# A change to a kernel

A Trainium2 kernel in raw Bass. Each change is traced through the code before it is run; then its result is given, and at the end why.

## The inputs

The reference program's inputs, by name, type and shape:

~~~text
x: float32 [8, 256, 256]
ctx_1024: float32 [8, 256, 256]
mask_1x1xSxS2_ik0: int32 [1, 1, 256, 256]
L0_xattn_Wq: float32 [256, 256]
L0_xattn_bq: float32 [256]
L0_xattn_Wk: float32 [256, 256]
L0_xattn_bk: float32 [256]
L0_xattn_Wv: float32 [256, 256]
L0_xattn_bv: float32 [256]
L0_xattn_Wo: float32 [256, 256]
L0_xattn_bo: float32 [256]
L0_ffn_gate_w: float32 [256, 8]
L0_ffn_w1: float32 [8, 256, 512]
L0_ffn_b1: float32 [8, 512]
L0_ffn_ln1_g: float32 [8, 512]
L0_ffn_ln1_b: float32 [8, 512]
L0_ffn_w2: float32 [8, 512, 256]
L0_ffn_b2: float32 [8, 256]
L0_ffn_ln_g: float32 [256]
L0_ffn_ln_b: float32 [256]
L1_xattn_Wq: float32 [256, 256]
L1_xattn_Wk: float32 [256, 256]
L1_xattn_Wv: float32 [256, 256]
L1_xattn_Wu: float32 [256, 256]
L1_xattn_bu: float32 [256]
L1_ffn_wg: float32 [32, 256]
L1_ffn_w1: float32 [32, 256, 256]
L1_ffn_w2: float32 [32, 256, 256]
L1_ffn_w3: float32 [32, 256, 256]
L1_ffn_sw1: float32 [256, 256]
L1_ffn_sw2: float32 [256, 256]
L1_ffn_sw3: float32 [256, 256]
~~~

## The kernel

This version passes the check below. Parts that the changes do not touch are left out, as marked.

~~~python
import numpy as np
import concourse.bass as bass
from concourse import mybir
from contextlib import ExitStack
fp32 = mybir.dt.float32
fp32r = mybir.dt.float32r
bf16 = mybir.dt.bfloat16
int32 = mybir.dt.int32
ALU = mybir.AluOpType
ACT = mybir.ActivationFunctionType
AX = mybir.AxisListType
P = 128
B, S, D = 8, 256, 256
N = B * S
NT = N // P
TB = S // P
KT = D // P
# ... lines 18 to 28 stand in the diff
TILES0 = N * K0 // P + E0 - 1 + 1
E1, K1, H1 = 32, 4, 256
# ... lines 31 to 33 left out
CAP = int(1.25 * N * K1 / E1)
SLOTS1 = E1 * CAP
SLOT_TILES = [(s, min(P, CAP - s)) for s in range(0, CAP, P)]
class Program:
# ... lines 38 to 45 left out
    def sem(self, name):
        if name not in self.sems:
            self.sems[name] = self.stack.enter_context(self.nc.semaphore(name))
        return self.sems[name]
    def pool_dma_sem(self, name):
        return self.lasting.enter_context(self.nc.semaphore(name))
    def renew_semaphores(self):
        sems = list(self.sems.values())
        def clear(engine, n):
            for sem in sems[n::5]:
                engine.sem_clear(sem)
# ... lines 57 to 74 left out
    def sb(self, name, shape, dtype):
        size = int(np.prod(shape[1:])) * (2 if dtype == bf16 else 4)
        at = self.top
        self.top = (at + size + 31) // 32 * 32
        assert self.top <= self.limit, (name, self.top)
# ... lines 80 to 87 stand in the diff
    c["x"] = p.sb("x_res", [P, NT, D], fp32)
# ... lines 89 to 97 stand in the diff
    c["mask_qk"] = p.sb("mask_qk", [P, TB, S], bf16)
    c["mask_kq"] = p.sb("mask_kq", [P, TB, S], bf16)
    c["minus_half"] = p.sb("minus_half", [P, NT], fp32)
    c["zero_row"] = p.sb("zero_row", [P, D], fp32)
# ... lines 102 to 114 stand in the diff
            nc.gpsimd.memset(c["ident"][:], 0.0).then_inc(ident_zero, 1)
            nc.gpsimd.memset(c["identb"][:], 0.0).then_inc(ident_zero, 1)
            nc.gpsimd.memset(c["zero_row"][:], 0.0).then_inc(made, 1)
            pool.wait_ge(ident_zero, 2)
            for n in ("ident", "identb"):
# ... lines 120 to 126 left out
class KeysAndValues:
    STORES = 3 * 16
    def __init__(self, p, c, l):
# ... lines 130 to 132 left out
        self.kk = [p.sb(f"k_parts{l}{u}", [P, 2, KT, S], fp32r) for u in (0, 1)]
        self.vv = [p.sb(f"v_ones{l}{u}", [P, TB, H, HV], fp32) for u in (0, 1)]
# ... lines 135 to 142 stand in the diff
        self.emptied = p.sem(f"kv_emptied{l}")
        self.stored = [p.sem(f"kv_stored{l}{u}") for u in (0, 1)]
# ... lines 145 to 147 left out
    def begin_act(self, act):
        for u in (0, 1):
            act.sem_inc(self.stored[u], self.STORES)
    def begin_dve(self, dve):
        for u in (0, 1):
            self.nc.vector.memset(self.vv[u][:, :, :, DH:DH + 1], 1.0).then_inc(self.ones, 1)
            self.nc.vector.memset(self.vv[u][:, :, :, DH + 1:HV], 0.0).then_inc(self.ones, 1)
# ... lines 155 to 157 left out
        sp.wait_ge(self.projected, b * 2 + 2)
        sp.dma_start(self.ctx[u][:], self.d["ctx"][bass.ds(b, 1)].rearrange("o p k t -> p (o k) t")).then_inc(self.ctx_loaded[u], 16)
# ... lines 160 to 169 stand in the diff
    def project(self, pe, b, u):
        nc, c, l, ctx = self.nc, self.c, self.l, self.ctx[u]
        pe.wait_ge(self.ctx_loaded[u], use_of(b, u) * 16 + 16)
# ... lines 173 to 179 left out
        for t in range(TB):
            for k in range(KT):
                last = nc.tensor.matmul(self.ps_v[u][:, t], ctx[:, k, t * P:(t + 1) * P], c[f"wv{l}"][:, k],
                                        start=k == 0, stop=k == KT - 1)
        last.then_inc(self.projected, 1)
    def high(self, act, b, u):
        nc, c = self.nc, self.c
        act.wait_ge(self.stored[u], (use_of(b, u) + 1) * self.STORES)
# ... lines 188 to 194 left out
    def low(self, dve, b, u):
        nc, c = self.nc, self.c
        dve.wait_ge(self.stored[u], (use_of(b, u) + 1) * self.STORES)
# ... lines 198 to 201 left out
                ins = nc.vector.scalar_tensor_tensor(self.kk[u][:, 1, m], self.ps_k[u][:, m], c["bk0"][:, m:m + 1],
                                                     high, ALU.add, ALU.subtract)
# ... lines 204 to 207 left out
        for t in range(TB):
            heads = self.ps_v[u][:, t].rearrange("p (h e) -> p h e", h=H)
            if self.l == 0:
                ins = nc.vector.tensor_tensor(self.vv[u][:, t, :, 0:DH], heads,
                                              c["bv0"][:].rearrange("p (h e) -> p h e", h=H), ALU.add)
            else:
                ins = nc.vector.tensor_copy(self.vv[u][:, t, :, 0:DH], heads)
        ins.then_inc(self.emptied, 1)
class Queries:
    def __init__(self, p, c, l):
        nc = self.nc = p.nc
        self.c, self.l, self.X = c, l, c["x"]
# ... lines 220 to 223 left out
        self.xnt = [p.sb(f"xnt{l}{u}", [P, KT, S], fp32) for u in (0, 1)]
        self.qq = [p.sb(f"q_parts{l}{u}", [P, 2, KT, S], fp32r) for u in (0, 1)]
# ... lines 226 to 232 stand in the diff
        self.q_done, self.q_high, self.q_low = p.sem(f"q_done{l}"), p.sem(f"q_high{l}"), p.sem(f"q_low{l}")
        self.stored = [p.sem(f"q_stored{l}{u}") for u in (0, 1)]
# ... lines 235 to 260 left out
                ins = nc.vector.scalar_tensor_tensor(self.qq[u][:, 1, m], self.ps_q[u][:, m], self.c["bq0"][:, m:m + 1],
                                                     high, ALU.add, ALU.subtract)
# ... lines 263 to 270 left out
    def begin_act(self, act):
        act.sem_inc(self.xt_copied, 2)
        for u in (0, 1):
            act.sem_inc(self.stored[u], 32)
# ... lines 275 to 290 left out
    def copy(self, act, b, u):
        act.wait_ge(self.xt_done, b + 3)
        act.wait_ge(self.q_done, b + 1)
        self.nc.scalar.activation(self.xnt[u][:], self.ps_t[u][:], ACT.Copy).then_inc(self.xt_copied, 1)
    def high(self, act, b, u):
        nc = self.nc
        act.wait_ge(self.q_done, b + 3)
        act.wait_ge(self.stored[u], use_of(b, u) * 32 + 32)
        for m in range(KT):
            if self.l == 0:
                ins = nc.scalar.activation(self.qq[u][:, 0, m], self.ps_q[u][:, m], ACT.Identity, bias=self.c["bq0"][:, m:m + 1])
            else:
                ins = nc.scalar.activation(self.qq[u][:, 0, m], self.ps_q[u][:, m], ACT.Copy)
        ins.then_inc(self.q_high, 1)
# ... lines 305 to 311 stand in the diff
            sp.wait_ge(self.stored[u], (B // 2 + 1) * 32)
def on(engine, step):
    return lambda b, u: step(engine, b, u)
def first_projections(p, c):
# ... lines 316 to 321 stand in the diff
    x_stats = p.sem("x_stats_done")
# ... lines 323 to 328 stand in the diff
        @block.gpsimd
        def _(pool):
            q.invert(pool, 1, range(NT))
        @block.tensor
# ... lines 333 to 353 stand in the diff
            kv.begin_dve(dve)
            q.begin_dve(dve)
            dve.wait_ge(c["x_loaded"], 16)
            for t in range(NT):
# ... lines 358 to 365 stand in the diff
            in_steps(dve, B, [(0, on(dve, q.norm)), (0, on(dve, kv.low)), (2, on(dve, q.low))])
# ... lines 367 to 386 stand in the diff
    O = p.sb(f"attn{l}", [P, TB, D], fp32)
# ... lines 388 to 400 stand in the diff
    scored = p.sem(f"scored{l}")
# ... lines 402 to 423 stand in the diff
    def exists(b, ahead):
        return not isinstance(b, int) or 0 <= b + ahead < B
    def each_batch(engine, f):
        f(0, 0)
        f(1, 1)
        with engine.Fori(0, B // 2 - 2) as i:
# ... lines 430 to 433 left out
    with nc.Block() as block:
        @block.gpsimd
        def _(pool):
            nc.gpsimd.memset(QS[0][32:64].bitcast(fp32), 0.0).then_inc(first_set, 1)
            nc.gpsimd.memset(QS[0][ROW_PAD:STACK].bitcast(fp32), 0.0).then_inc(first_set, 1)
            nc.gpsimd.memset(KS[0][ROW_PAD:STACK].bitcast(fp32), 1.0).then_inc(first_set, 1)
            nc.gpsimd.memset(QS[1][32:64].bitcast(fp32), 0.0).then_inc(stacks_set, 1)
            nc.gpsimd.memset(QS[1][ROW_PAD:STACK].bitcast(fp32), 0.0).then_inc(stacks_set, 1)
            nc.gpsimd.memset(KS[1][32:64].bitcast(fp32), 0.0).then_inc(stacks_set, 1)
            nc.gpsimd.memset(KS[1][ROW_PAD:STACK].bitcast(fp32), 1.0).then_inc(stacks_set, 1)
# ... lines 444 to 446 left out
            def batch(b, u):
# ... lines 448 to 453 left out
                if exists(b, -1):
# ... lines 455 to 457 left out
                if exists(b, -2) and l == 1:
# ... lines 459 to 465 left out
                pool.wait_ge(R.xn_kept, B + 2)
# ... lines 467 to 502 stand in the diff
            if fill:
                sp.wait_ge(c["filled"], B * c["FILLS"] * 16)
        @block.tensor
        def _(pe):
            pe.sem_inc(mixed, 2 * H)
            pe.sem_inc(vt_turned, 2)
            def score(b, u, n):
# ... lines 510 to 545 stand in the diff
                    pe.wait_ge(o_scaled, b + 1)
                    pe.wait_ge(x_added, b + 1)
                for qt in range(TB):
                    last = nc.tensor.transpose(ps_o[:, qt, g * P:(g + 1) * P], VT[:, g % 2, qt * P:(qt + 1) * P], c["ident"][:])
                last.then_inc(vt_turned, 1)
# ... lines 551 to 557 stand in the diff
                                                   c["ident"][:])
                last.then_inc(o_turned, 1)
            def project(b):
                pe.wait_ge(ot_copied, b + 1)
                for t in range(TB):
                    for k in range(KT):
                        last = nc.tensor.matmul(ps_y[:, t], OT[:, k, t * P:(t + 1) * P], c[f"wo{l}"][:, k],
# ... lines 565 to 595 stand in the diff
                            turn_mixed(b - 1, G - 1)
                        if h == TURN_O:
                            if exists(b, -2):
                                pe.wait_ge(R.exp_done, b * TB)
# ... lines 600 to 609 stand in the diff
            pe.wait_ge(R.exp_done, B * TB)
            turn_o(B - 1)
            project(B - 1)
            R.count(pe, B - 2, ps_m)
            R.turn(pe, B - 1, 1, ps_m)
            R.logits(pe, B - 1, ps_m)
            pe.wait_ge(R.exp_done, (B + 1) * TB)
            R.count(pe, B - 1, ps_m)
        @block.vector
        def _(dve):
            dve.sem_inc(reduced, 2)
            dve.sem_inc(o_scaled, 1)
# ... lines 622 to 638 stand in the diff
                nc.vector.reciprocal(RINV[:], sums[:, :, :, DH]).then_inc(rinv_done, 1)
            def normalise(b, t):
                dve.wait_ge(rinv_done, b + 1)
                ins = nc.vector.tensor_tensor(O[:, t].rearrange("p (h e) -> p h e", h=H), sums[:, t, :, 0:DH],
                                              RINV[:, t].unsqueeze(2).broadcast_to([P, H, DH]), ALU.mult)
                if t == TB - 1:
                    ins.then_inc(o_scaled, 1)
            def add(b):
                dve.wait_ge(bias_added, b * TB + TB)
                dve.wait_ge(y_done, b + 1)
                at = X[:, bass.ds(b * TB, TB), :]
# ... lines 650 to 652 left out
                R.stats(dve, b, t)
# ... lines 654 to 668 stand in the diff
                                R.choose(dve, b - 2, parts.pop(0))
                    for part in parts:
                        R.choose(dve, b - 2, part)
                    if exists(b, -1):
                        if h == NORMALISE:
                            invert(b - 1)
                        if h > NORMALISE and h - NORMALISE <= TB:
                            normalise(b - 1, h - NORMALISE - 1)
                        if h == ADD:
                            add(b - 1)
                        if h > ADD and h - ADD <= TB:
                            stats(b - 1, h - ADD - 1)
                        if h == R_NORM - 1:
# ... lines 682 to 707 left out
        def _(act):
            act.sem_inc(probs_done, 2)
            act.sem_inc(vt_copied, 1)
            R.begin_act(act)
            def copy_mixed(b, g):
                act.wait_ge(mixed, b * H + (g + 1) * HQ + 2 * H)
                act.wait_ge(vt_turned, b * G + g + 1)
                nc.scalar.activation(VT[:, g % 2], ps_v[:, 0:S], ACT.Copy).then_inc(vt_copied, 1)
            def copy_o(b):
                act.wait_ge(o_turned, b + 1)
                nc.scalar.activation(OT[:].rearrange("p k t -> p (k t)"), ps_m[:], ACT.Copy).then_inc(ot_copied, 1)
            def batch(b, u):
                for h in range(H):
# ... lines 721 to 728 stand in the diff
                    if exists(b, -2):
                        if h == R_COPY:
                            R.copy_turned(act, b - 2, ps_m)
                        if h == R_EXP:
                            R.exp(act, b - 2, ps_m)
                    if h == COPY_O and exists(b, -1):
                        copy_o(b - 1)
            each_batch(act, batch)
            copy_mixed(B - 1, G - 1)
            R.copy_turned(act, B - 2, ps_m)
            R.exp(act, B - 2, ps_m)
            copy_o(B - 1)
            R.copy_turned(act, B - 1, ps_m)
            R.exp(act, B - 1, ps_m)
    psum.close()
def in_steps(engine, n, stages, unroll=2):
    most = max(lag for lag, _ in stages)
    first = (most + unroll - 1) // unroll
    last = n // unroll
# ... lines 748 to 762 left out
    c["before"] = p.sb("before", [P, P], bf16)
# ... lines 764 to 789 left out
class Routing:
    def __init__(self, p, c, l, E, K):
        nc = p.nc
        self.nc, self.c, self.l, self.E, self.K = nc, c, l, E, K
        self.X = c["x"]
# ... lines 795 to 849 left out
        self.places_read = p.sem(f"m{l}_places_read")
        self.slots_done = p.sem(f"m{l}_slots_done")
        self.STEPS = 13 if l == 0 else 26
    def begin_dve(self, dve):
        dve.sem_inc(self.xn_done, 1)
        dve.sem_inc(self.step, self.STEPS)
        self.nc.vector.memset(self.carry[:], 0.0).then_inc(self.places_read, 1)
# ... lines 857 to 898 left out
    def turn(self, pe, r, u, bank):
        pe.wait_ge(self.xn_done, r + 2)
        pe.wait_ge(self.places_read, r + 1)
# ... lines 902 to 906 left out
    def copy_turned(self, act, r, bank):
# ... lines 908 to 911 left out
        self.nc.scalar.activation(self.xnt[:].rearrange("p k t -> p (k t)"), bank[:], ACT.Copy).then_inc(self.xt_copied, 1)
# ... lines 913 to 922 left out
    def top(self, dve, r, bank):
        dve.wait_ge(self.logits_done, r + 2)
        dve.wait_ge(self.exp_done, r * TB + TB)
        self.nc.vector.tensor_reduce(self.ntop[:], bank[:, 0:TB * self.E].rearrange("p (t e) -> p t e", t=TB), AX.X, ALU.max,
                                     negate=True).then_inc(self.top_done, 1)
# ... lines 928 to 933 left out
    def chain(self, dve, r):
# ... lines 935 to 937 left out
        def ready():
            dve.wait_ge(self.step, (r + 1) * self.STEPS + self.done)
        return then, ready
    def choose(self, dve, r, part):
# ... lines 942 to 1008 left out
        if part == 8:
            ready()
            with nc.allow_low_precision(reason="the sums are 0 or 1"):
                nc.vector.tensor_reduce(self.M[:].rearrange("p t e -> p (t e)"), self.hot[:].rearrange("p k t e -> p (t e) k"),
                                        AX.X, ALU.add).then_inc(self.chosen, 1)
# ... lines 1014 to 1027 left out
        nc.tensor.matmul(bank[:, 0:TB * E], self.c["before"][:], self.M[:].rearrange("p t e -> p (t e)"), start=True, stop=False)
# ... lines 1029 to 1034 left out
    def place(self, dve, r, u, bank):
# ... lines 1036 to 1038 left out
        dve.wait_ge(self.places_read, r + 1)
# ... lines 1040 to 1043 left out
        nc.vector.tensor_tensor(self.carry[:], self.carry[:], bank[:, TB * E:(TB + 1) * E], ALU.add)\
            .then_inc(self.places_read, 1)
# ... lines 1046 to 1082 left out
def place_first(p, c):
    nc = p.nc
    E, K = E0, K0
    SLOT = c["slot"] = p.sb("slot0", [P, K, NT], int32)
# ... lines 1087 to 1108 left out
    with nc.Block() as block:
# ... lines 1110 to 1124 left out
        def _(pe):
# ... lines 1126 to 1128 left out
            nc.tensor.transpose(ps_ln[:], ln_rows[:], c["ident"][0:2 * E0 * HT0, 0:2 * E0 * HT0]).then_inc(ln_turned, 1)
# ... lines 1130 to 1136 left out
        def _(dve):
            done = [0]
            def then(ins):
                ins.then_inc(step, 1)
                done[0] += 1
                dve.wait_ge(step, done[0])
# ... lines 1143 to 1172 left out
def experts_first(p, c):
# ... lines 1174 to 1189 left out
    psum = ExitStack()
# ... lines 1191 to 1200 left out
    with nc.Block() as block:
# ... lines 1202 to 1210 left out
        def _(pe):
# ... lines 1212 to 1215 left out
            def turn_x(j, u):
                pe.wait_ge(x_loaded[u], use_of(j, u, NB) * 16 + 16)
                pe.wait_ge(x_copied, j + 1)
                for k in range(KT):
                    last = nc.tensor.transpose(ps_x[u % 2][:, k * P:(k + 1) * P], xg[u][:, k * P:(k + 1) * P], c["ident"][:])
# ... lines 1221 to 1233 left out
                    last = nc.tensor.transpose(ps_t[u % 2][:, k * P:(k + 1) * P], hs[u][:, k * P:(k + 1) * P], c["ident"][:])
# ... lines 1235 to 1245 left out
        def _(act):
            act.sem_inc(x_copied, 2)
            act.sem_inc(h_gelu, 2)
            def copy_x(j, u):
                act.wait_ge(x_turned, j + 1 + NB)
                act.wait_ge(h_made, j + 1)
                nc.scalar.activation(xt[u % 2][:].rearrange("p k t -> p (k t)"), ps_x[u % 2][:, 0:D], ACT.Copy).then_inc(x_copied, 1)
# ... lines 1253 to 1267 left out
        def _(dve):
# ... lines 1269 to 1287 left out
            def bias_y(j, u):
                e = dve.value_load(TE[0:1, bass.ds(j, 1)], min_val=0, max_val=E0 - 1)
                dve.wait_ge(y_made, j + 3)
                dve.wait_ge(y_stored[u], use_of(j, u, NB) * 16 + 16)
# ... lines 1292 to 1301 left out
def use_of(j, u, buffers=2):
    return (j - u) // buffers
def combine_first(p, c):
    nc = p.nc
    X, XN, W, SLOT = c["x"], c["xn"], c["weight"], c["slot"]
# ... lines 1307 to 1320 left out
    loaded = p.sem("ln_loaded")
# ... lines 1322 to 1324 left out
    normed, scaled, added = p.sem("f_normed"), p.sem("f_scaled"), p.sem("f_added")
    done, done_stats = p.sem("x_mixture_added"), p.sem("x_new_stats")
    with nc.Block() as block:
        @block.sync
        def _(sp):
            for buf, n in zip(gb, ("ln_g", "ln_b")):
                sp.dma_start(buf[:], across_partitions(p.dram["m0_" + n], D)).then_inc(loaded, 16)
# ... lines 1332 to 1362 left out
        def _(dve):
            dve.wait_ge(loaded, 32)
# ... lines 1365 to 1381 left out
            def norm(t):
                dve.wait_ge(rstd_done, t + 1)
                nc.vector.tensor_scalar(f[t % NF][:], f[t % NF][:], mv[:, t % NF, 0:1], rs[:, t % NF:t % NF + 1],
                                        ALU.subtract, ALU.mult).then_inc(normed, 1)
            def scale(t):
                dve.wait_ge(normed, t + 1)
                nc.vector.tensor_tensor(f[t % NF][:], f[t % NF][:], gb[0][:], ALU.mult).then_inc(scaled, 1)
            def add(t):
                dve.wait_ge(scaled, t + 1)
                nc.vector.tensor_tensor(f[t % NF][:], f[t % NF][:], X[:, t], ALU.add).then_inc(added, 1)
            def shift(t):
                dve.wait_ge(added, t + 1)
                nc.vector.tensor_tensor(X[:, t], f[t % NF][:], gb[1][:], ALU.add).then_inc(done, 1)
            def new_stats(t):
                dve.wait_ge(done, t + 1)
                nc.vector.bn_stats(c["stats"][:, t], X[:, t]).then_inc(done_stats, 1)
# ... lines 1398 to 1418 left out
class Gated:
    def __init__(self, p):
# ... lines 1421 to 1428 left out
        self.psum = ExitStack()
        self.ps_a, self.ps_b, self.ps_y = (self.psum.enter_context(nc.psum_tensor(f"ps_m1{n}", [P, 2, 512], fp32)) for n in "aby")
        self.shared_loaded, self.shared_high, self.shared_low = (p.sem("shared_w_" + n) for n in ("loaded", "high", "low"))
# ... lines 1432 to 1469 left out
    def high_x(self, act, item, u, x, n):
        act.wait_ge(self.up_made, (item + 1) * HT1)
        self.nc.scalar.activation(self.xp[0][u][:, :, 0:n], x, ACT.Copy).then_inc(self.x_high, 1)
# ... lines 1473 to 1477 left out
    def high_gated(self, act, item, u, n):
        act.wait_ge(self.down_made, item - 1 + self.NB)
        act.wait_ge(self.gated, (item + 3) * HT1)
        self.nc.scalar.activation(self.gp[0][u][:, :, 0:n], self.gt[u][:, :, 0:n], ACT.Copy).then_inc(self.g_high, 1)
# ... lines 1482 to 1491 left out
    def low_gated(self, dve, item, u, n):
        dve.wait_ge(self.g_high, item + 1)
        self.nc.vector.tensor_tensor(self.gp[1][u][:, :, 0:n], self.gt[u][:, :, 0:n], self.gp[0][u][:, :, 0:n].bitcast(fp32),
                                     ALU.subtract).then_inc(self.g_low, 1)
def experts_second(p, c, R, F):
# ... lines 1497 to 1508 left out
    psum = ExitStack()
# ... lines 1510 to 1515 left out
    with nc.Block() as block:
# ... lines 1517 to 1537 left out
        def _(pool):
            R.scatter(pool, B - 1, (B - 1) % 2)
            pool.sem_inc(w_low, 2 * NB)
            def split(e, u):
# ... lines 1542 to 1545 left out
                nc.gpsimd.tensor_tensor(dnw[1][u][:], w[u][:, 2], dnw[0][u][:].bitcast(fp32), ALU.subtract).then_inc(w_low, 1)
# ... lines 1547 to 1551 left out
        def _(pe):
            F.begin_pe(pe)
            pe.sem_inc(x_turned, NB)
            def turn(e, u):
                pe.wait_ge(x_loaded[u], use_of(e, u, NB) * 32 + 32)
# ... lines 1557 to 1570 left out
        def _(act):
# ... lines 1572 to 1574 left out
            def high_weights(e, u):
                act.wait_ge(w_loaded[u], use_of(e, u, NB) * 48 + 48)
                act.wait_ge(F.up_made, (e + 1) * HT1)
                nc.scalar.activation(upw[0][u % 2][:], w[u][:, 0:2], ACT.Copy).then_inc(w_high, 1)
                act.wait_ge(F.down_made, e + 1)
                nc.scalar.activation(dnw[0][u][:], w[u][:, 2], ACT.Copy).then_inc(w_high, 1)
# ... lines 1581 to 1591 left out
            nc.scalar.activation(F.shared_parts[0][:], F.shared[:], ACT.Copy).then_inc(F.shared_high, 1)
        @block.vector
        def _(dve):
            F.begin_dve(dve)
            def copy_y(e, u):
                dve.wait_ge(F.down_made, e + 1 + NB)
                dve.wait_ge(y_stored[u], use_of(e, u, NB) * 32 + 32)
# ... lines 1599 to 1604 left out
def combine_second(p, c, F):
    nc = p.nc
    X, XNT, W, SLOT = c["x"], c["xnt"], c["weight"], c["slot_read"]
# ... lines 1608 to 1612 left out
    added, done = p.sem("z_added"), p.sem("out_stored")
    out = p.dram["out"].rearrange("(t p) d -> t p d", p=P)
    with nc.Block() as block:
        @block.sync
        def _(sp):
            for t in range(NT):
                sp.wait_ge(added, K1 * (t + 1))
                sp.dma_start(out[t], X[:, t]).then_inc(done, 16)
            sp.wait_ge(done, 16 * NT)
# ... lines 1622 to 1664 left out
def prepare_mixtures(p, c):
# ... lines 1666 to 1673 left out
    def fill(sp, b):
        for l in (0, 1):
            rows = c[f"slots_in{l}"].rearrange("(b p n) d -> b p n d", b=B, p=P)
            sp.dma_start(rows[bass.ds(b, 1)].rearrange("o p n d -> p (o n) d"),
                         c["zero_row"][:].unsqueeze(1).broadcast_to([P, rows.shape[2], D])).then_inc(c["filled"], 16)
# ... lines 1679 to 1741 left out
~~~

## The check

Each version is built for the chip and then run in the instruction-level simulator with its race detector on. The run must end, and the outputs must be finite and agree with the reference within bounds. A version can fail by a data race, a semaphore race, a deadlock, NaN or inf, wrong values, a read of memory that it has not written, or a refusal by the build. The simulator fills memory that was never written with NaN and refuses most reads of bytes that still belong to an earlier tile.

## Change 1, to the kernel above

~~~diff
--- before.py
+++ after.py
@@ -18,11 +18,13 @@
 H, DH = 16, 16
 HV = 32
 HQ = P // HV
+HM = H // KT
 NEG = -float(2 ** 100)
 EPS = 1e-5
 ROW_PAD = 64
 ROW_MAX = ROW_PAD + 1
 STACK = ROW_MAX + 2
+KV_LOADS = (1 + HM + 1) * 16
 E0, K0, H0 = 8, 2, 512
 HT0 = H0 // P
 CHOOSE = 10
@@ -80,8 +82,15 @@
         return self.nc.alloc_sbuf_tensor_at(name, shape, dtype, offset=at)
     def scratch(self, name, shape, dtype):
         return self.nc.dram_tensor(name, shape, dtype, kind="Internal").ap()
+def by_element(w):
+    return w[:].rearrange("p k (m h e) -> p (k m) e h", m=KT, e=DH)
+def by_head(w):
+    return w[:].rearrange("p k (m e h) -> p (k m) e h", m=KT, e=DH)
 def across_partitions(ap, n):
     return bass.AP(ap.tensor, ap.offset, [[0, P], [1, n]])
+def load_by_element(engine, dst, src, done):
+    for h in range(HM):
+        engine.dma_start(dst[h::HM], src[h * DH:(h + 1) * DH]).then_inc(done, 16)
 def load_constants(p):
     nc, d = p.nc, p.dram
     c = {}
@@ -89,9 +98,10 @@
     for l in (0, 1):
         for w in ("q", "k", "v", "o"):
             c[f"w{w}{l}"] = p.sb(f"w{w}{l}", [P, KT, D], fp32)
+    c["wk0_in"] = p.sb("wk0_in", [P, KT, D], fp32)
     for n in ("bq0", "bk0"):
         c[n] = p.sb(n, [P, KT], fp32)
-    for n in ("bv0", "bo0", "bo1"):
+    for n in ("bo0", "bo1"):
         c[n] = p.sb(n, [P, D], fp32)
     c["ident"] = p.sb("ident", [P, P], fp32)
     c["identb"] = p.sb("identb", [P, P], bf16)
@@ -102,13 +112,13 @@
     c["stats"] = p.sb("x_stats", [P, NT, 6], fp32)
     c["kv_loaded"], c["x_loaded"], made = p.sem("kv_weights_loaded"), p.sem("x_loaded"), p.sem("constants_made")
     ident_zero = p.sem("identity_zeroed")
+    c["wk0_loaded"] = p.sem("wk0_loaded")
     with nc.Block() as block:
         @block.sync
         def _(sp):
-            for w in ("k", "v"):
-                sp.dma_start(c[f"w{w}0"][:], d[f"w{w}0"]).then_inc(c["kv_loaded"], 16)
-            sp.dma_start(c["bk0"][:], d["bk0"]).then_inc(c["kv_loaded"], 16)
-            sp.dma_start(c["bv0"][:], across_partitions(d["bv0"], D)).then_inc(c["kv_loaded"], 16)
+            sp.dma_start(c["wk0_in"][:], d["wk0"]).then_inc(c["wk0_loaded"], 16)
+            sp.dma_start(c["wv0"][:], d["wv0"]).then_inc(c["kv_loaded"], 16)
+            load_by_element(sp, c["bk0"], d["bk0"], c["kv_loaded"])
             sp.dma_start(c["x"][:], d["x"].rearrange("(t p) d -> p t d", p=P)).then_inc(c["x_loaded"], 16)
         @block.gpsimd
         def _(pool):
@@ -135,8 +145,8 @@
         self.psum = ExitStack()
         self.ps_k = [self.psum.enter_context(nc.psum_tensor(f"ps_k{l}{u}", [P, KT, S], fp32)) for u in (0, 1)]
         self.ps_v = [self.psum.enter_context(nc.psum_tensor(f"ps_v{l}{u}", [P, TB, D], fp32)) for u in (0, 1)]
-        self.kd = c[f"kd{l}"] = p.scratch(f"kd{l}", [2, D, N], fp32)
-        self.vd = c[f"vd{l}"] = p.scratch(f"vd{l}", [N, H * HV], fp32)
+        self.kd = c[f"kd{l}"] = p.scratch(f"kd{l}", [2, B, KT, P, S], fp32)
+        self.vd = c[f"vd{l}"] = p.scratch(f"vd{l}", [B, P, TB * H * HV], fp32)
         self.ctx_loaded = [p.sem(f"ctx_loaded{l}{u}") for u in (0, 1)]
         self.projected = p.sem(f"kv_projected{l}")
         self.high_done = p.sem(f"k_high{l}")
@@ -160,10 +170,10 @@
     def store(self, sp, b, u):
         sp.wait_ge(self.emptied, b * 2 + 2 + 4)
         for part in (0, 1):
-            sp.dma_start(self.kd[part, :, bass.ds(b * S, S)].rearrange("(m p) t -> p m t", p=P),
+            sp.dma_start(self.kd[part, bass.ds(b, 1)].rearrange("o m p t -> p (o m) t"),
                          self.kk[u][:, part].bitcast(fp32)).then_inc(self.stored[u], 16)
-        sp.dma_start(self.vd[bass.ds(b * S, S), :].rearrange("(t p) e -> p t e", p=P),
-                     self.vv[u][:].rearrange("p t h e -> p t (h e)")).then_inc(self.stored[u], 16)
+        sp.dma_start(self.vd[bass.ds(b, 1)].rearrange("o p e -> p (o e)"),
+                     self.vv[u][:].rearrange("p t h e -> p (t h e)")).then_inc(self.stored[u], 16)
     def end(self, sp):
         for u in (0, 1):
             sp.wait_ge(self.stored[u], (B // 2 + 1) * self.STORES)
@@ -226,7 +236,7 @@
         self.psum = ExitStack()
         self.ps_t = [self.psum.enter_context(nc.psum_tensor(f"ps_xt{l}{u}", [P, KT, S], fp32)) for u in (0, 1)]
         self.ps_q = [self.psum.enter_context(nc.psum_tensor(f"ps_q{l}{u}", [P, KT, S], fp32)) for u in (0, 1)]
-        self.qd = c[f"qd{l}"] = p.scratch(f"qd{l}", [2, D, N], fp32)
+        self.qd = c[f"qd{l}"] = p.scratch(f"qd{l}", [2, B, KT, P, S], fp32)
         self.aggregated, self.tiles = p.sem(f"x_aggregated{l}"), 0
         self.var_done, self.rstd_done = p.sem(f"var_done{l}"), p.sem(f"rstd_done{l}")
         self.xn_done, self.xt_done, self.xt_copied = p.sem(f"xn_done{l}"), p.sem(f"xt_done{l}"), p.sem(f"xt_copied{l}")
@@ -305,7 +315,7 @@
     def store(self, sp, b, u):
         sp.wait_ge(self.q_low, b + 3)
         for part in (0, 1):
-            sp.dma_start(self.qd[part, :, bass.ds(b * S, S)].rearrange("(m p) t -> p m t", p=P),
+            sp.dma_start(self.qd[part, bass.ds(b, 1)].rearrange("o m p t -> p (o m) t"),
                          self.qq[u][:, part].bitcast(fp32)).then_inc(self.stored[u], 16)
     def end(self, sp):
         for u in (0, 1):
@@ -316,6 +326,9 @@
     nc, d = p.nc, p.dram
     start = p.top
     raw = p.sb("mask_raw", [P, 2, TB, S], int32)
+    c["bv0"] = p.sb("bv0", [P, D], fp32)
+    raw_w = {w: p.sb(f"{w}_in", [P, KT, D], fp32) for w in ("wq0", "wk1", "wq1")}
+    ordered = p.sem("wk0_ordered")
     q_loaded, rest_loaded, scaled = p.sem("q_weights_loaded"), p.sem("constants_loaded"), p.sem("constants_scaled")
     kv, q = KeysAndValues(p, c, 0), Queries(p, c, 0)
     p.top = start
@@ -323,6 +336,7 @@
     with nc.Block() as block:
         @block.sync
         def _(sp):
+            sp.dma_start(c["bv0"][:], across_partitions(d["bv0"], D)).then_inc(c["kv_loaded"], 16)
             in_steps(sp, B, [(0, on(sp, kv.load)), (2, on(sp, kv.store)), (3, on(sp, q.store))])
             kv.end(sp)
             q.end(sp)
@@ -333,21 +347,24 @@
         def _(pe):
             kv.begin_pe(pe)
             q.begin_pe(pe)
-            pe.wait_ge(c["kv_loaded"], 64)
+            pe.wait_ge(c["kv_loaded"], KV_LOADS)
+            pe.wait_ge(ordered, 1)
             in_steps(pe, B, [(0, on(pe, kv.project)), (0, on(pe, q.transposes)), (1, on(pe, q.project))])
         @block.scalar
         def _(act):
             kv.begin_act(act)
             q.begin_act(act)
-            act.dma_start(c["wq0"][:], d["wq0"]).then_inc(q_loaded, 16)
-            act.dma_start(c["bq0"][:], d["bq0"]).then_inc(q_loaded, 16)
+            act.dma_start(raw_w["wq0"][:], d["wq0"]).then_inc(q_loaded, 16)
+            load_by_element(act, c["bq0"], d["bq0"], q_loaded)
             act.dma_start(raw[:, 0], d["mask_qk"]).then_inc(rest_loaded, 16)
             act.dma_start(raw[:, 1], d["mask_kq"]).then_inc(rest_loaded, 16)
             for w in ("wo0", "wk1", "wv1", "wq1", "wo1"):
-                act.dma_start(c[w][:], d[w]).then_inc(rest_loaded, 16)
+                act.dma_start((raw_w[w] if w in raw_w else c[w])[:], d[w]).then_inc(rest_loaded, 16)
             for n in ("bo0", "bo1"):
                 act.dma_start(c[n][:], across_partitions(d[n], D)).then_inc(rest_loaded, 16)
-            act.wait_ge(c["kv_loaded"], 64)
+            act.wait_ge(c["wk0_loaded"], 16)
+            nc.scalar.activation(by_head(c["wk0"]), by_element(c["wk0_in"]), ACT.Copy).then_inc(ordered, 1)
+            act.wait_ge(c["kv_loaded"], KV_LOADS)
             in_steps(act, B, [(0, on(act, kv.high)), (0, on(act, q.copy)), (1, on(act, q.high))])
         @block.vector
         def _(dve):
@@ -358,8 +375,8 @@
                 nc.vector.bn_stats(c["stats"][:, t], c["x"][:, t]).then_inc(x_stats, 1)
             dve.wait_ge(x_stats, NT)
             q.aggregate(dve, range(NT))
-            dve.wait_ge(q_loaded, 32)
-            nc.vector.tensor_scalar(c["wq0"][:], c["wq0"][:], DH ** -0.5, None, ALU.mult).then_inc(scaled, 1)
+            dve.wait_ge(q_loaded, 16 + HM * 16)
+            nc.vector.tensor_scalar(by_head(c["wq0"]), by_element(raw_w["wq0"]), DH ** -0.5, None, ALU.mult).then_inc(scaled, 1)
             nc.vector.tensor_scalar(c["bq0"][:], c["bq0"][:], DH ** -0.5, None, ALU.mult).then_inc(scaled, 1)
             dve.wait_ge(scaled, 2)
             dve.wait_ge(q.rstd_done, 1)
@@ -367,20 +384,23 @@
             dve.wait_ge(rest_loaded, 16 * 9)
             for n, m in enumerate(("mask_qk", "mask_kq")):
                 nc.vector.tensor_scalar(c[m][:], raw[:, n], 0, NEG, ALU.is_equal, ALU.mult).then_inc(scaled, 1)
-            nc.vector.tensor_scalar(c["wq1"][:], c["wq1"][:], D ** -0.5, None, ALU.mult).then_inc(scaled, 1)
-            dve.wait_ge(scaled, 5)
+            nc.vector.tensor_scalar(by_head(c["wq1"]), by_element(raw_w["wq1"]), D ** -0.5, None, ALU.mult).then_inc(scaled, 1)
+            nc.vector.tensor_copy(by_head(c["wk1"]), by_element(raw_w["wk1"])).then_inc(scaled, 1)
+            dve.wait_ge(scaled, 6)
     q.psum.close()
     kv.psum.close()
 def attention(p, c, l, R, fill):
     nc = p.nc
     masked = l == 0
+    HH = H // 2
+    assert HH == HM
     start = p.top
     KS = [p.sb(f"k_stack{l}{u}", [STACK, H, S], fp32r) for u in (0, 1)]
     QS = [p.sb(f"q_stack{l}{u}", [STACK, H, S], fp32r) for u in (0, 1)]
     V = [p.sb(f"v{l}{u}", [P, TB, H, HV], fp32) for u in (0, 1)]
     NMAX = [p.sb(f"neg_max{l}{u}", [P, TB, H], fp32) for u in (0, 1)]
-    MT = p.sb(f"neg_max_t{l}", [H, 2, S], fp32r)
-    NP = 4
+    MT = p.sb(f"neg_max_t{l}", [HH, 2, 2, S], fp32r)
+    NP = 2 * HQ
     PT = p.sb(f"probs{l}", [P, NP, TB, S], fp32)
     VT = p.sb(f"mixed_t{l}", [P, 2, S], fp32)
     RINV = p.sb(f"rinv{l}", [P, TB, H], fp32)
@@ -388,13 +408,13 @@
     OT = p.sb(f"attn_t{l}", [P, KT, S], fp32)
     p.top = start
     psum = ExitStack()
-    ps_s = [psum.enter_context(nc.psum_tensor(f"ps_s{l}{u}", [P, 2, S], fp32)) for u in (0, 1)]
+    ps_s = [psum.enter_context(nc.psum_tensor(f"ps_s{l}{u}", [P, TB, S], fp32)) for u in (0, 1)]
     ps_p = [psum.enter_context(nc.psum_tensor(f"ps_p{l}{u}", [P, TB, S], fp32)) for u in (0, 1)]
     ps_v = psum.enter_context(nc.psum_tensor(f"ps_vt{l}", [P, 512], fp32))
     ps_o = psum.enter_context(nc.psum_tensor(f"ps_o{l}", [P, TB, 512], fp32))
     ps_m = psum.enter_context(nc.psum_tensor(f"ps_m{l}", [P, 512], fp32))
     ps_y = ps_o[:, 0].rearrange("p (t d) -> p t d", t=TB)
-    md = p.scratch(f"md{l}", [B, 2, H, S], fp32)
+    md = p.scratch(f"md{l}", [B, 2, 2, HH, S], fp32)
     X = c["x"]
     first_set, stacks_set = p.sem(f"first_stacks_set{l}"), p.sem(f"stacks_set{l}")
     loaded = [[p.sem(f"kqv_loaded{l}{u}{part}") for part in (0, 1)] for u in (0, 1)]
@@ -402,22 +422,23 @@
     reduced = p.sem(f"max_reduced{l}")
     max_turned = p.sem(f"max_turned{l}")
     max_split = p.sem(f"max_split{l}")
-    max_stored, max_loaded = p.sem(f"max_stored{l}"), p.sem(f"max_loaded{l}")
+    max_stored = p.sem(f"max_stored{l}")
+    max_loaded = [p.sem(f"max_loaded{l}{part}") for part in (0, 1)]
     shifted = p.sem(f"scores_shifted{l}")
     probs_done = p.sem(f"probs_done{l}")
     mixed = p.sem(f"values_mixed{l}")
     o_scaled, o_turned, ot_copied = p.sem(f"o_scaled{l}"), p.sem(f"o_turned{l}"), p.sem(f"ot_copied{l}")
     vt_copied, vt_turned = p.sem(f"vt_copied{l}"), p.sem(f"vt_turned{l}")
     y_done, x_added, bias_added = p.sem(f"y_done{l}"), p.sem(f"x_added{l}"), p.sem(f"bias_added{l}")
-    LOADS = 7 * 16
-    HH = H // 2
+    v_loaded = [p.sem(f"v_loaded{l}{u}") for u in (0, 1)]
+    LOADS = 6 * 16
     G = H // HQ
-    UNITS = (1, 1, 2, 1, 2, 1, 2, 2, 2, 2, 0, 0, 0, 0, 0, 0)
-    assert sum(UNITS) == H and sum(UNITS[:6]) == HH
-    TURN_MAXIMA = 10
+    UNITS = (2, 1, 1, 1, 1, 1, 1, 1, 1, 1, 1, 1, 1, 1, 1, 0)
+    TURN_MAXIMA = {8: 0, 15: 1}
+    assert sum(UNITS) == H and sum(UNITS[:8]) >= HH
     TURN_MIXED = {10: 0, 12: 1, 14: 2}
-    TURN_LAST, NORMALISE, TURN_O, COPY_O, PROJECT, ADD = 1, 2, 5, 6, 7, 8
-    R_TURN, R_COPY, R_LOGITS, R_EXP, R_NORM, R_COUNT, R_PLACE = 0, 1, 2, 4, 12, 14, 14
+    MIX_LAST, TURN_LAST, NORMALISE, TURN_O, COPY_O, PROJECT, ADD = 1, 2, 3, 6, 7, 8, 9
+    R_TURN, R_COPY, R_LOGITS, R_EXP, R_NORM, R_COUNT, R_PLACE = 0, 1, 2, 4, 12, 13, 13
     R_CHOOSE = {6: (0,), 7: (1, 2), 8: (3, 4), 9: (5, 6), 10: (7, 8), 11: (9,)}
     def units(h):
         return range(sum(UNITS[:h]), sum(UNITS[:h + 1]))
@@ -467,36 +488,46 @@
         @block.sync
         def _(sp):
             def load(b, u, part):
-                sp.wait_ge(mixed, b * H + (part + 1) * HH)
+                if exists(b, -2):
+                    sp.wait_ge(shifted, (b - 2) * H + (part + 1) * HH)
                 heads = slice(part * HH, (part + 1) * HH)
                 for name, buf, parts in (("kd", KS[u], (0, 1, 0)), ("qd", QS[u], (0, 0, 1))):
                     for row, hl in enumerate(parts):
-                        src = c[f"{name}{l}"][hl, :, bass.ds(b * S, S)].rearrange("(h e) t -> e h t", h=H)
-                        sp.dma_start(buf[row * DH:(row + 1) * DH, heads].bitcast(fp32), src[:, heads])\
+                        src = c[f"{name}{l}"][hl, bass.ds(b, 1), part].rearrange("o (e h) t -> (o e) (h t)", h=HH)
+                        sp.dma_start(buf[row * DH:(row + 1) * DH, heads].rearrange("e h t -> e (h t)").bitcast(fp32), src)\
                             .then_inc(loaded[u][part], 16)
-                sp.dma_start(V[u][:, :, heads],
-                             c[f"vd{l}"][bass.ds(b * S, S), :].rearrange("(t p) (h e) -> p t h e", p=P, h=H)[:, :, heads])\
-                    .then_inc(loaded[u][part], 16)
-            def maxima(b, u):
-                sp.wait_ge(max_split, b * 2 + 2)
-                sp.dma_start(md[bass.ds(b, 1)].rearrange("o a h t -> h (o a) t"), MT[:].bitcast(fp32)).then_inc(max_stored, 16)
-                sp.wait_ge(max_stored, b * 16 + 16)
-                sp.dma_start(QS[u][ROW_MAX:STACK].rearrange("a h t -> a (h t)").bitcast(fp32),
-                             md[bass.ds(b, 1)].rearrange("o a h t -> (o a) (h t)")).then_inc(max_loaded, 16)
+            def load_v(b, u):
+                sp.wait_ge(mixed, b * H + H)
+                sp.dma_start(V[u][:].rearrange("p t h e -> p (t h e)"),
+                             c[f"vd{l}"][bass.ds(b, 1)].rearrange("o p e -> p (o e)")).then_inc(v_loaded[u], 16)
+            def maxima(b, u, part):
+                sp.wait_ge(max_split, b * 4 + part * 2 + 2)
+                sp.dma_start(md[bass.ds(b, 1), part].rearrange("o a h t -> h (o a) t"), MT[:, part].bitcast(fp32))\
+                    .then_inc(max_stored, 16)
+                sp.wait_ge(max_stored, b * 32 + part * 16 + 16)
+                sp.dma_start(QS[u][ROW_MAX:STACK, part * HH:(part + 1) * HH].rearrange("a h t -> a (h t)").bitcast(fp32),
+                             md[bass.ds(b, 1), part].rearrange("o a h t -> (o a) (h t)")).then_inc(max_loaded[part], 16)
             sp.dma_start(R.gate[:], p.dram[f"m{l}_gate_w"]).then_inc(R.gate_loaded, 16)
             sp.wait_ge(first_set, 4)
             load(0, 0, 0)
             load(0, 0, 1)
+            load_v(0, 0)
             sp.wait_ge(stacks_set, 4)
             load(1, 1, 0)
-            maxima(0, 0)
+            maxima(0, 0, 0)
+            maxima(0, 0, 1)
             def batch(b, u):
                 if exists(b, 1):
                     load(b + 1, 1 - u, 1)
+                    if exists(b, -1):
+                        maxima(b, u, 1)
+                    load_v(b + 1, 1 - u)
+                elif exists(b, -1):
+                    maxima(b, u, 1)
                 if exists(b, 2):
                     load(b + 2, u, 0)
                 if exists(b, 1):
-                    maxima(b + 1, 1 - u)
+                    maxima(b + 1, 1 - u, 0)
                 if fill:
                     fill(sp, b)
             each_batch(sp, batch)
@@ -510,36 +541,41 @@
                 if n % HH == 0:
                     pe.wait_ge(loaded[u][n // HH], (use_of(b, u) + 1) * LOADS)
                 pe.wait_ge(reduced, b * H + n + 1)
-                bank, qt = ps_s[n % 2], n % 2
-                for j in (0, 1):
-                    h = 2 * (n // 2) + j
-                    last = nc.tensor.matmul(bank[:, j], QS[u][0:ROW_PAD + 1, h, qt * P:(qt + 1) * P], KS[u][0:ROW_PAD + 1, h],
-                                            start=True, stop=not masked)
-                    if masked:
-                        last = nc.tensor.matmul(bank[:, j], c["identb"][:], c["mask_qk"][:, qt], start=False, stop=True)
+                bank = ps_s[n % 2]
+                if masked:
+                    nc.tensor.matmul(bank[:].rearrange("p t k -> p (t k)"), c["identb"][:],
+                                     c["mask_qk"][:].rearrange("p t k -> p (t k)"), start=True, stop=False)
+                for qt in range(TB):
+                    last = nc.tensor.matmul(bank[:, qt], QS[u][0:ROW_PAD + 1, n, qt * P:(qt + 1) * P], KS[u][0:ROW_PAD + 1, n],
+                                            start=not masked, stop=not masked or qt == TB - 1)
                 last.then_inc(scored, 1)
-            def turn_maxima(b, u):
-                pe.wait_ge(reduced, b * H + H + 2)
+            def turn_maxima(b, u, part):
+                pe.wait_ge(reduced, b * H + (part + 1) * HH + 2)
                 for qt in range(TB):
-                    last = nc.tensor.transpose(ps_m[0:H, qt * P:(qt + 1) * P], NMAX[u][:, qt], c["ident"][:])
+                    last = nc.tensor.transpose(ps_m[0:HH, qt * P:(qt + 1) * P], NMAX[u][:, qt, part * HH:(part + 1) * HH],
+                                               c["ident"][:])
                 last.then_inc(max_turned, 1)
             def shift(b, u, h):
                 pe.wait_ge(probs_done, b * H + h + 1)
+                bank = ps_p[h % 2]
+                if masked:
+                    nc.tensor.matmul(bank[:].rearrange("p t k -> p (t k)"), c["identb"][:],
+                                     c["mask_kq"][:].rearrange("p t k -> p (t k)"), start=True, stop=False)
                 for kt in range(TB):
-                    last = nc.tensor.matmul(ps_p[h % 2][:, kt], KS[u][:, h, kt * P:(kt + 1) * P], QS[u][:, h],
-                                            start=True, stop=not masked)
-                    if masked:
-                        last = nc.tensor.matmul(ps_p[h % 2][:, kt], c["identb"][:], c["mask_kq"][:, kt],
-                                                start=False, stop=True)
+                    last = nc.tensor.matmul(bank[:, kt], KS[u][:, h, kt * P:(kt + 1) * P], QS[u][:, h],
+                                            start=not masked, stop=not masked or kt == TB - 1)
                 last.then_inc(shifted, 1)
-            def mix(b, u, h):
-                pe.wait_ge(probs_done, b * H + h + 3)
-                if h % HQ == 0:
-                    pe.wait_ge(vt_copied, b * G + h // HQ + 1)
-                rows = ps_v[h % HQ * HV:(h % HQ + 1) * HV, 0:S]
+            def mix(b, u, g):
+                pe.wait_ge(probs_done, b * H + (g + 1) * HQ + 2)
+                pe.wait_ge(vt_copied, b * G + g + 1)
+                if g == 0:
+                    pe.wait_ge(v_loaded[u], (use_of(b, u) + 1) * 16)
                 for kt in range(TB):
-                    last = nc.tensor.matmul(rows, V[u][:, kt, h], PT[:, h % NP, kt], start=kt == 0, stop=kt == TB - 1)
-                last.then_inc(mixed, 1)
+                    for j in range(HQ):
+                        h = g * HQ + j
+                        last = nc.tensor.matmul(ps_v[j * HV:(j + 1) * HV, 0:S], V[u][:, kt, h], PT[:, h % NP, kt],
+                                                start=kt == 0, stop=kt == TB - 1)
+                last.then_inc(mixed, HQ)
             def turn_mixed(b, g):
                 pe.wait_ge(vt_copied, b * G + g + 2)
                 if g == 0:
@@ -551,7 +587,7 @@
             def turn_o(b):
                 pe.wait_ge(o_scaled, b + 2)
                 if isinstance(b, int) and b == 0:
-                    pe.wait_ge(max_split, b * 2 + 4)
+                    pe.wait_ge(max_split, b * 4 + 6)
                 for k in range(KT):
                     for t in range(TB):
                         last = nc.tensor.transpose(ps_m[:, k * S + t * P:k * S + (t + 1) * P], O[:, t, k * P:(k + 1) * P],
@@ -565,31 +601,36 @@
                                                 start=k == 0, stop=k == KT - 1)
                 last.then_inc(y_done, 1)
             R.begin_pe(pe)
-            for n in range(H):
+            for n in range(HH):
                 score(0, 0, n)
-            turn_maxima(0, 0)
+            turn_maxima(0, 0, 0)
+            for n in range(HH, H):
+                score(0, 0, n)
+            pe.wait_ge(max_split, 2)
+            turn_maxima(0, 0, 1)
             pe.wait_ge(stacks_set, 4)
             def batch(b, u):
-                pe.wait_ge(max_loaded, b * 16 + 16)
                 for h in range(H):
+                    if h % HH == 0:
+                        pe.wait_ge(max_loaded[h // HH], b * 16 + 16)
                     shift(b, u, h)
                     if exists(b, 1):
                         for n in units(h):
                             score(b + 1, 1 - u, n)
-                    if h >= 1:
-                        mix(b, u, h - 1)
-                    elif exists(b, -1):
-                        mix(b - 1, 1 - u, H - 1)
-                    if exists(b, 1) and h == TURN_MAXIMA:
-                        turn_maxima(b + 1, 1 - u)
+                    if h % HQ == MIX_LAST:
+                        if h > MIX_LAST:
+                            mix(b, u, h // HQ - 1)
+                        elif exists(b, -1):
+                            mix(b - 1, 1 - u, G - 1)
                     if exists(b, -2):
                         if h == R_TURN:
+                            pe.wait_ge(max_split, b * 4 + 4)
                             R.turn(pe, b - 2, u, ps_m)
                         if h == R_LOGITS:
                             R.logits(pe, b - 2, ps_m)
                         if h == R_COUNT:
                             if exists(b, 1):
-                                pe.wait_ge(max_split, b * 2 + 4)
+                                pe.wait_ge(max_split, b * 4 + 6)
                             R.count(pe, b - 2, ps_m)
                     if exists(b, -1):
                         if h == TURN_LAST:
@@ -600,10 +641,14 @@
                             turn_o(b - 1)
                         if h == PROJECT:
                             project(b - 1)
+                    if exists(b, 1) and h in TURN_MAXIMA:
+                        if TURN_MAXIMA[h] == 1 and exists(b, -2):
+                            pe.wait_ge(R.places_read, b)
+                        turn_maxima(b + 1, 1 - u, TURN_MAXIMA[h])
                     if h in TURN_MIXED:
                         turn_mixed(b, TURN_MIXED[h])
             each_batch(pe, batch)
-            mix(B - 1, (B - 1) % 2, H - 1)
+            mix(B - 1, (B - 1) % 2, G - 1)
             turn_mixed(B - 1, G - 1)
             R.turn(pe, B - 2, 0, ps_m)
             R.logits(pe, B - 2, ps_m)
@@ -622,17 +667,15 @@
             dve.sem_inc(x_added, 1)
             def reduce(b, u, n):
                 dve.wait_ge(scored, b * H + n + 1)
-                hp = 2 * (n // 2)
-                nc.vector.tensor_reduce(NMAX[u][:, n % 2, hp:hp + 2], ps_s[n % 2][:], AX.X, ALU.max,
-                                        negate=True).then_inc(reduced, 1)
-            def split_maxima(b):
-                dve.wait_ge(max_turned, b + 1)
+                nc.vector.tensor_reduce(NMAX[u][:, :, n], ps_s[n % 2][:], AX.X, ALU.max, negate=True).then_inc(reduced, 1)
+            def split_maxima(b, part):
+                dve.wait_ge(max_turned, b * 2 + part + 1)
                 if exists(b, -1):
-                    dve.wait_ge(max_stored, b * 16)
-                rows = ps_m[0:H, 0:S]
-                nc.vector.tensor_copy(MT[:, 0], rows).then_inc(max_split, 1)
-                dve.wait_ge(max_split, b * 2 + 1)
-                nc.vector.tensor_tensor(MT[:, 1], rows, MT[:, 0].bitcast(fp32), ALU.subtract).then_inc(max_split, 1)
+                    dve.wait_ge(max_stored, b * 32 + part * 16 - 16)
+                rows = ps_m[0:HH, 0:S]
+                nc.vector.tensor_copy(MT[:, part, 0], rows).then_inc(max_split, 1)
+                dve.wait_ge(max_split, b * 4 + part * 2 + 1)
+                nc.vector.tensor_tensor(MT[:, part, 1], rows, MT[:, part, 0].bitcast(fp32), ALU.subtract).then_inc(max_split, 1)
             sums = ps_o[:].rearrange("p t (h e) -> p t h e", h=H)
             def invert(b):
                 dve.wait_ge(vt_turned, (b + 1) * G + 2)
@@ -654,15 +697,18 @@
             rinv_done = p.sem(f"rinv_done{l}")
             R.begin_dve(dve)
             nc.vector.memset(KS[0][32:64].bitcast(fp32), 0.0).then_inc(first_set, 1)
-            for n in range(H):
+            for n in range(HH):
                 reduce(0, 0, n)
-            split_maxima(0)
+            split_maxima(0, 0)
+            for n in range(HH, H):
+                reduce(0, 0, n)
+            split_maxima(0, 1)
             def batch(b, u):
                 for h in range(H):
                     parts = list(R_CHOOSE.get(h, ())) if exists(b, -2) else []
                     if exists(b, 1):
-                        if h == TURN_MAXIMA:
-                            split_maxima(b + 1)
+                        if h in TURN_MAXIMA:
+                            split_maxima(b + 1, TURN_MAXIMA[h])
                         for n in units(h):
                             reduce(b + 1, 1 - u, n)
                             if parts:
@@ -721,8 +767,8 @@
                     act.wait_ge(shifted, b * H + h + 1)
                     act.wait_ge(mixed, b * H + h + 1 + 2 * H - NP)
                     nc.scalar.activation(PT[:, h % NP], ps_p[h % 2][:], ACT.Exp).then_inc(probs_done, 1)
-                    if h % HQ == 0:
-                        if h > 0:
+                    if h % HQ == MIX_LAST:
+                        if h > MIX_LAST:
                             copy_mixed(b, h // HQ - 1)
                         elif exists(b, -1):
                             copy_mixed(b - 1, G - 1)
~~~

### Trace

1. The hunks in order.
 - Constants: `HM = 8`, `KV_LOADS = 10*16 = 160`.
 - Helpers: `by_element`, `by_head`, `load_by_element`.
 - `load_constants`: new `wk0_in`; `bv0` moves out; new semaphore `wk0_loaded`.
 - Scratch `kd`, `qd` become `[2,B,KT,P,S]`, `vd` becomes `[B,P,1024]`; both stores follow.
 - `first_projections`: raw weights in a temporary area, `ordered`, new counts.
 - Attention allocation: `MT` is 4096 bytes, `NP` 8 (`PT` 16 KiB), `md` and `max_loaded` split, `v_loaded` new.
 - Schedule: `UNITS`, `TURN_MAXIMA`, `MIX_LAST` and the later slots.
 - SP: `load`, `load_v`, `maxima` by part. PE: `score`, `turn_maxima`, `shift`, `mix`, order of batch. DVE: `reduce`, `split_maxima`. ACT: `copy_mixed` at h%4==1.

2. Column order. `by_head` sends source column m*128+h*16+e to m*128+e*8+h, so projected partition e*8+h of chunk m is head m*8+h. The bias must follow: `dst[h::HM]` names partitions h, h+8, ..., 16 of them, from rows h*16..h*16+15, hence e*8+h. The merged (k m) dimension has step 128 and count 4; with e and h that is three free dimensions. `wk0`, `wq0`, `wq1` and `wk1` are all reordered, so q and k agree. V and `wo` keep natural order. Consistent.

3. Load counts. `kv_loaded`: wv0, eight bk0 pieces, bv0 = 160. `q_loaded`: wq0 plus eight = 144, the wait's `16 + HM*16`. `rest_loaded`: 2+5+2 = 9. `scaled`: 2+2+1+1 = 6. `wk0` is written by ACT after `wk0_loaded` 16 and read by PE after `ordered` 1. The raw tiles are allocated before kv and q and `p.top` returns only afterwards, so nothing overlays them in the block.

4. DRAM layout. Store writes kd[part,b,m,p,t]; load takes chunk `part` as `(e h) t -> e (h t)` with h=8, giving [16,2048] against rows of 16 partitions and eight heads. V is 1024 elements per partition on both sides. Six DMAs give `LOADS = 96`. All shapes match.

5. Does `load` overwrite stacks still read? It waits `shifted >= (b-2)*16 + (part+1)*8`. For b=2 part 0 that is 8: shifts 0..7 of batch 0 are done, and its scores were earlier on PE, whose matmuls complete in order per the Trainium skill's tensor engine page. For b=0,1 no earlier reader exists. `load_v(b)` waits (b+1)*16; `mixed` starts at 32 and after batch b-2 is 32+(b-1)*16, the same number. Closed.

6. SP against PE for deadlock. Middle batch b=3: SP runs load(4,·,1) at shifted 48, maxima(3,1) at max_split 16, load_v(4) at mixed 80, load(5,·,0) at shifted 56, maxima(4,0) at max_split 18. PE produces these at: end of batch 2; split from PE batch 2 h=15; mix(2,3) at batch 3 h=1; h=7; turn at h=8. PE needs load(4,·,1) at h=7 (n=8) and max_loaded[1] at h=8, both before load_v or independent of later PE work. Batch 7 takes the `elif` and runs maxima(7,1). No cycle.

7. `PT` with eight slots. exp(b,h) waits mixed >= 16b+h+25. h=0 needs 28+16b in steps of four: group 2 of b-1, which held heads 8..11, so slot 0 is free. h=4 needs 32+16b, issued at PE h=1; h=8 needs 36+16b, mix(b,0) at PE h=5, which needs only exps 0..3. Closed. `v_loaded` is awaited at g=0, and the four row strips are four quadrants, so each start clears only its own bits.

8. Masked scores. The mask matmul starts over all 512 columns, setting bits; both halves then add with start=False. Bank and mask agree on qt and on kt. Unmasked halves start separately, and a cleared bit does not alter the first half's data. `stop` is set only on the second half's matmul, and the PSUM page states that last_mm has no observable effect on hardware.

9. Score banks: score n waits reduced b*16+n+1 with 2 initial, so reduce n-2 is done, same bank. DVE writes `[P,TB]` into `NMAX[u][:, :, n]`. PE turn part 0 at h=8 needs reduces 0..7; DVE has made 0..8 before its h=8 split. Part 1 at h=15 needs n=15, made at h=14.

10. Who orders `ps_m`? Batch b>=2: R.turn waits max_split 4b+4, both splits of b. turn_o waits exp_done. turn_maxima(b+1,0) at h=8 follows `project`, which waited ot_copied. R.count waits 4b+6, split (b+1,0). turn_maxima(b+1,1) waits places_read b; the initial 1 plus place(0..b-2) equals b. Closed for these.

11. Batches 0 and 1 lack R.count. Is turn_maxima(b+1,1) after split(b+1,0)? It waits for reduce n=15, which follows the split on DVE. Also turn_o(0) in batch 1 waits only max_split 6, while split (1,1) brings 8. It also waits o_scaled 2, from normalise(0), later on DVE than that split. The skill states the Vector queue is strict FIFO and the next op starts after the pipe empties. `low` likewise marks only its last DVE instruction before a DMA reads all tiles. Ordered.

12. At batch 0 h=8, turn_maxima(1,0) follows max_loaded[1] 16, hence max_split 4. Good.

13. `MT` reuse: split(b,part) waits max_stored b*32+part*16-16, exactly store (b-1,part). For b+1=1, part 1 needs 32, both prologue stores. `max_loaded[part]` can receive its next increment only after a later PE turn, so no wait is met by a foreign increment.

14. Is `last.then_inc(mixed, HQ)` legal? The Trainium skill's overview says compute semaphores increment by 1. The printed code has `pe.sem_inc(mixed, 2 * H)`, but that is an instruction of another kind. Every reader uses >=, so a jump of 4 does no harm to values. Whether the builder rejects it is not shown; this stays a doubt.

15. Later slots: copy_mixed(b,2) at h=13 needs g=0 turned at h=10; copy_mixed(b-1,3) at h=1 needs g=1. turn_mixed(b,0) at h=10 needs x_added from DVE h=9, whose y_done comes from PE h=8. Stats at 10 and 11 precede the `R_NORM - 1` work in that step; its waits are left out. Space growth is some 12 KiB and the total cannot be formed.

16. Weighing: no fault is certain. The riskiest new access is turn_o(0) writing `ps_m` behind split (1,1); the o_scaled wait with DVE order closes it. What remains is the increment of 4 and the unseen total of space. The forecast is a pass.

Verdict before the run: it passes the check (chance of passing: 77 in 100).

### Result

The version passed the check. It also gave the right result on a Trainium2 chip.

## Why change 1 passed

A near version failed with a data race:

~~~text
PsumBankConflict: PSUM bank conflict (core 0): Activation READ(ps_m0) and the earlier PE WRITE(ps_m0) both use PSUM bank 7, partitions 0-31, and nothing orders them: the earlier instruction is PE instruction #391 and engine Activation is only synchronized with PE instructions through #380.
Prior Instruction I-1631 :  PE Matmult out=[dt.float32@ps_m0_set+128:[[512, 8], [1, 128]]] in=[dt.float32@ident_63_set:[[128, 128], [1, 128]], dt.float32@neg_max00_811_set+16:[[32, 128], [1, 8]]] start_tensor_calc=True stop_tensor_calc=True is_transpose=True tile_size=(128, 32) tile_position=(0, 0)  update:S[max_turned0]++1
[cut]
~~~

From that version to this one:

~~~diff
--- before.py
+++ after.py
@@ -623,8 +623,4 @@
                         elif exists(b, -1):
                             mix(b - 1, 1 - u, G - 1)
-                    if exists(b, 1) and h in TURN_MAXIMA:
-                        if TURN_MAXIMA[h] == 1 and exists(b, -2):
-                            pe.wait_ge(R.places_read, b)
-                        turn_maxima(b + 1, 1 - u, TURN_MAXIMA[h])
                     if exists(b, -2):
                         if h == R_TURN:
@@ -646,4 +642,8 @@
                         if h == PROJECT:
                             project(b - 1)
+                    if exists(b, 1) and h in TURN_MAXIMA:
+                        if TURN_MAXIMA[h] == 1 and exists(b, -2):
+                            pe.wait_ge(R.places_read, b)
+                        turn_maxima(b + 1, 1 - u, TURN_MAXIMA[h])
                     if h in TURN_MIXED:
                         turn_mixed(b, TURN_MIXED[h])
~~~

In a batch with a predecessor, several engines take turns on `ps_m`. At h = 7, ACT's `copy_o(b - 1)` reads it. At h = 8, PE's `turn_maxima(b + 1, 1 - u, 0)` overwrites it. The line that separates them is `pe.wait_ge(ot_copied, b + 1)` at the head of `project`. `PROJECT` is also 8, and in this version `project(b - 1)` is issued before the transposes.

The near version had the `TURN_MAXIMA` block above `project`, so nothing made PE wait for `copy_o`. `turn_maxima`'s own wait, on `reduced`, concerns only DVE.

The message's PE write takes eight columns at offset 16 of `neg_max00` and writes at `ps_m0` + 128. That is `qt` = 1, part 0, buffer 0. The reading instruction is cut. It is likely `copy_o(0)` in batch 1: its wait on `o_turned` orders ACT behind `turn_o`, not behind the later `turn_maxima(2, 0, 0)`. ACT being synchronized only through #380 while the write is #391 fits that.

The rule is in the message: two engines on one PSUM bank and partitions must be ordered. The PSUM page says the same per bank and quadrant, and reports that such collisions raise an error on the chip and mostly give wrong read data. The near version on a chip: not run.

The trace in hindsight. The forecast was right. Step 10 decided it: `turn_maxima(b+1,0)` at h=8 "follows `project`, which waited ot_copied", the very order the near version lacked. Step 16 gave first place to another access, `turn_o(0)` behind split (1,1).

Step 11, "the next op starts after the pipe empties": the VectorE page adds that a next op that is not held starts earlier. The queue's FIFO order does stand there.

Step 15, "some 12 KiB": `PT` adds 8, `MT` 2, `wk0_in` 2, and `bv0` leaves with 1, so 11 KiB.

The pass settles that the builder accepts `last.then_inc(mixed, HQ)` and that the space suffices. Step 15 left the waits behind `R_NORM - 1` open, in left-out lines.

To carry over. When a change moves or splits a write to a shared PSUM bank within a schedule slot, check which wait on the writing engine covers the last reader on another engine. If that wait sits inside a neighbouring step such as `project`, the order of steps within the slot matters.
